# A change to a kernel

A Trainium2 kernel in raw Bass. Each change is traced through the code before it is run; then its result is given, and at the end why.

## The inputs

From the reference program:

~~~python
kernel_name = 'mk_xattn_seq_d2_seqx_r8_39a634'
~~~

The reference program's inputs, by name, type and shape:

~~~text
x: float32 [16, 64, 256]
ctx_2048: float32 [16, 64, 256]
mask_BxS2_bf1: bool [16, 64]
L0_xattn_w_qk: float32 [64, 64]
L0_xattn_w_v: float32 [64, 64]
L0_xattn_b_v: float32 [64]
L0_xattn_w_t: float32 [64, 64]
L0_xattn_b_t: float32 [64]
L1_xattn_ln1_w: float32 [256]
L1_xattn_ln1_b: float32 [256]
L1_xattn_q_w: float32 [256, 256]
L1_xattn_q_b: float32 [256]
L1_xattn_k_w: float32 [256, 256]
L1_xattn_k_b: float32 [256]
L1_xattn_v_w: float32 [256, 256]
L1_xattn_v_b: float32 [256]
L1_xattn_cproj_w: float32 [256, 256]
L1_xattn_cproj_b: float32 [256]
L1_xattn_ln2_w: float32 [256]
L1_xattn_ln2_b: float32 [256]
L1_xattn_fc_w: float32 [256, 1024]
L1_xattn_fc_b: float32 [1024]
L1_xattn_proj_w: float32 [1024, 256]
L1_xattn_proj_b: float32 [256]
~~~

## The kernel

This version passes the check below. Parts that the changes do not touch are left out, as marked.

~~~python
from contextlib import ExitStack
import concourse.bass as bass
from concourse import mybir
F32 = mybir.dt.float32
F32R = mybir.dt.float32r
U8 = mybir.dt.uint8
BF16 = mybir.dt.bfloat16
ALU = mybir.AluOpType
ACT = mybir.ActivationFunctionType
AX = mybir.AxisListType
P = 128
BANK = 512
EXP_LN_SET = 6
MASKED = -3.3895313892515355e38
LN_EPS = 1e-5
COLSUM_EPS = 1e-7
LN1_W, LN1_B, Q_B, K_B, V_B, LN2_W, LN2_B = range(0, 14, 2)
FC_B = 14
L0_BV, L0_BT = 22, 23
VEC_ROWS = 24
def xattn_two_layers(nc, A, out):
    B, C, D = A["x"].shape
    H = 16
    HD = D // H
    FF = A["L1_xattn_fc_w"].shape[1]
    N = B // 2
    HALVES = 2
    NH = N // HALVES
    TOK = NH * P
    G = D // P
    J = P // (2 * HD)
    HP = G * J
    M = FF // P
    SCALE = float(HD) ** -0.5
    W = BANK
    WPARTS = 2 * G * FF // W
    with ExitStack() as ctx:
        def sb(name, shape, dt=F32):
            return ctx.enter_context(nc.sbuf_tensor(name, shape, dt))
        def sem(name):
            return ctx.enter_context(nc.semaphore(name))
# ... lines 42 to 50 left out
        ones = sb("ones", [P, P])
# ... lines 52 to 59 left out
        wv = sb("wv", [P, G, D])
        wc = sb("wc", [P, G, D])
        wstage = sb("wstage", [P, 2, W])
        wfc = [sb("wfc_hi", [P, G, FF], F32R), sb("wfc_lo", [P, G, FF], F32R)]
        wpj = [sb("wpj_hi", [P, M, D], F32R), sb("wpj_lo", [P, M, D], F32R)]
        cproj_b = sb("cproj_b", [P, D])
        proj_b = sb("proj_b", [P, D])
        mask8 = sb("mask8", [P, N, C], U8)
        maskrow = sb("maskrow", [P, N, C], BF16)
        is_row = sb("is_row", [P, 2])
        select = sb("select", [P, 2, C], BF16)
        rows = sb("rows", [P, N, D])
        ys = sb("ys", [P, N, D])
# ... lines 73 to 82 left out
        csln = sb("csln", [P, D])
        csinv = sb("csinv", [P, D])
        mixn = sb("mixn", [P, D])
        rin = sb("rin", [P, 2, D])
        rout = sb("rout", [P, D])
        stats = sb("stats", [P, 2, 6])
        mv = sb("mv", [P, 2, 2])
        vareps = sb("vareps", [P, 2, 1])
        rstd = sb("rstd", [P, 2, 1])
        shift = sb("shift", [P, 2, 1])
        xn = sb("xn", [P, 2, D])
        x1T = sb("x1T", [P, G, TOK])
        queries = sb("queries", [P, G, N * P])
        probs = sb("probs", [P, 2, G * BANK])
        smax = sb("smax", [P, H])
        psums = sb("psums", [P, 2, H])
        pinv = sb("pinv", [P, 2, H])
        prT = sb("prT", [P, HP, P])
        hdT = sb("hdT", [P, G, P])
        hn = sb("hn", [P, 2, D])
        hidf = sb("hidf", [P, G, P])
        hidT = [sb("hidT_hi", [P, G, N * P], F32R), sb("hidT_lo", [P, G, N * P], F32R)]
        act_ff = ys[:, 0:4, :].rearrange("p (k a) d -> p k (a d)", k=2)
        ff = [sb("ff_hi", [P, M, TOK], F32R), sb("ff_lo", [P, M, TOK], F32R)]
        psum = ctx.enter_context(nc.psum_tensor("psum", [P, 8, BANK], F32))
        PROJ0, ENERGY, MIX, WTX, TURN, FILL = 0, 1, 3, 5, 6, 7
        MLP_BANKS = [4, 5, 4, 5]
        SETUP_WT, SETUP_GRAM, SETUP_WTV, SETUP_VEC0, SETUP_WTBV, SETUP_VEC = 6, 5, 3, 4, 4, 6
        PROBST, HEADS = 4, 6
# ... lines 112 to 115 left out
        w_loaded = {k: sem("w_loaded_" + k) for k in ("k", "v", "q", "c", "cb", "pb", "mask")}
        part_loaded = [sem("part_loaded0"), sem("part_loaded1")]
        diag_zeroed, ones_ready, ident_ready, zeros_ready = map(sem, ("diag_zeroed", "ones_ready", "ident_ready",
                                                                      "zeros_ready"))
        vec0_turned, vec0_ready, vec_turned, vec_ready, wt_turned, wt_ready = map(sem, (
            "vec0_turned", "vec0_ready", "vec_turned", "vec_ready", "wt_turned", "wt_ready"))
        bv_ready, gram_made, gram_ready, wtv_made, wtv_ready, wtbv_made, wtbv_ready = map(sem, (
            "bv_ready", "gram_made", "gram_ready", "wtv_made", "wtv_ready", "wtbv_made", "wtbv_ready"))
        mask_ready, mask_zeroed, is_row_ready, select_ready, parity_ready, keys_b_ready, stored = map(sem, (
            "mask_ready", "mask_zeroed", "is_row_ready", "select_ready", "parity_ready", "keys_b_ready",
                                                                   "stored"))
        S = {k: sem(k) for k in (
            "part_hi part_lo ctx_turned ctx_ready keys_made keys_ready values_made values_ready "
            "proj_made proj_ready energy_made energy_max energy_exp rowsum_inv scaled_u mixed wtx_made colsum_ln "
            "colsum_inv mix_normed relu_in relu_out x1_ready x1_stats x1_meanvar x1_vareps x1_rstd x1_normed x1_turned "
            "x1t_ready queries_made queries_ready x1_plus_bias scores_made scores_max scores_shifted "
            "probs_exp probs_sum probs_inv probs_ready probs_turned probst_ready heads_made heads_ready attn_made "
            "hidden_ready hid_stats hid_meanvar hid_vareps hid_rstd hid_shift hid_normed hid_turned hidf_ready hid_hi hid_lo "
            "hid_plus_bias fc_made gelu_ready ff_hi ff_lo mlp_made out_ready").split()}
        def wait(eng, name, count):
            if count > 0:
                eng.wait_ge(S[name], count)
        def bank(n):
            return psum[:, n, :]
        def halfbank(n, k):
            return psum[:, n, k * D:(k + 1) * D]
        def col(i):
            return vec[:, i:i + 1]
        def pairs(t, a, b):
            return t[2 * a:2 * b].rearrange("(n e) c m -> (e c) n m", e=2)
        LOADS = [(0, 1), (1, NH), (NH, N)]
        def landed(eng, sems, n):
            for (a, b), s in zip(LOADS, sems):
                if a <= n < b:
                    eng.wait_ge(s, 16)
        def part(c):
            if c < WPARTS // 2:
                g, b = c * W // FF, c % (FF // W)
                return wstage[:, c % 2, :], wfc[0][:, g, b * W:(b + 1) * W], wfc[1][:, g, b * W:(b + 1) * W]
            m = (c - WPARTS // 2) * (W // D)
            return (wstage[:, c % 2, :].rearrange("p (m n) -> p m n", n=D), wpj[0][:, m:m + W // D, :],
                    wpj[1][:, m:m + W // D, :])
        HEAD_HALVES = [slice(0, H // 2), slice(H // 2, H)]
        scores_ps = psum[:, 0:J, 0:G * P]
        probsT_ps = psum[:, PROBST:PROBST + 2, :].rearrange("p a (b t) -> p (a b) t", t=P)
        AT = N + 1
        STEPS = range(-1, AT + N + 3)
        UNITS = [(kind, h, i) for h in range(HALVES) for kind in ("ctx", "keys", "values") for i in range(2)]
        FILL_E = {0: 1}
        FILL_A = {-1: 0, 1: 3, 2: 5, 4: 6, 6: 7, AT + 2: 11}
        FILL_B = {0: 2, 1: 4, N - 1: 8}
        FILL_C = {N: 9, AT: 10}
        UNITS_BEFORE = [9, 11]
        WARM_UP = 6
        SPLIT = {1: 0, 2: 1, 3: 2, 4: 3, 5: 4, 6: 5, 7: 6, AT + 5: 7}
        MLP = {AT + 6.6: [("fc", 0), ("fc", 1)], AT + 7: [("fc", 2)], AT + 7.3: [("fc", 3)],
               AT + 7.6: [("fc", 4), ("fc", 5)], AT + 8: [("fc", 6)], AT + 8.3: [("fc", 7)], AT + 8.6: [("pj", 0)],
               AT + 9: [("pj", 1)], AT + 10: [("pj", 2)], AT + 10.6: [("pj", 3)]}
        def queries_bank(h, g):
            return FILL if g == 1 else (PROJ0, TURN)[h]
        def units(at, t):
            return [UNITS[at[t]]] if t in at else []
        block = ctx.enter_context(nc.Block())
        def load_vec(eng, layer, name, at, done):
            v = A[f"L{layer}_xattn_" + name]
            if layer == 0:
                dst = vec0_rows[at - L0_BV:at - L0_BV + 1, :].rearrange("r (e c) -> r e c", e=2)
                src = v.rearrange("(r o c) -> r o c", r=1, o=1).broadcast_to([1, 2, C])
            else:
                dst, src = vec_rows[at:at + v.shape[0] // P, :], v.rearrange("(r p) -> r p", p=P)
            eng.dma_start(dst, src).then_inc(done, 16)
        def load_twice(eng, name, w, done):
            src = A["L0_xattn_" + name].rearrange("(o c) m -> o c m", o=1).broadcast_to([2, C, C])
            eng.dma_start(w[:], src).then_inc(done, 16)
        def load_weight(eng, name, w, s):
            eng.dma_start(w[:], A["L1_xattn_" + name].rearrange("(g p) n -> p g n", p=P)).then_inc(w_loaded[s], 16)
        def load_pairs(eng, name, dst, sems, i):
            a, b = LOADS[i]
            eng.dma_start(dst[:, a:b, :], pairs(A[name], a, b)).then_inc(sems[i], 16)
        @block.sync
        def _(sp):
# ... lines 197 to 219 left out
            for n in range(N):
                wait(sp, "out_ready", n + 1)
                sp.dma_start(pairs(out, n, n + 1), rows[:, n:n + 1, :]).then_inc(stored, 16)
            sp.wait_ge(stored, N * 16)
        @block.gpsimd
        def _(pool):
            pool.memset(ones[:], 1.0).then_inc(ones_ready, 1)
            pool.wait_ge(ones_ready, 1)
            pool.affine_select(out=ident[:], in_=ones[:], compare_op=ALU.is_equal, fill=0.0, base=0,
                               pattern=[[-1, P]], channel_multiplier=1).then_inc(ident_ready, 1)
            load_vec(pool, 0, "b_v", L0_BV, vec0_loaded)
            load_vec(pool, 0, "b_t", L0_BT, vec0_loaded)
            pool.memset(half_power[:], -0.5).then_inc(zeros_ready, 1)
            pool.memset(uext[:], 1.0).then_inc(zeros_ready, 1)
            pool.memset(vals[:], 0.0).then_inc(zeros_ready, 1)
            pool.memset(mask8[:], 0).then_inc(mask_zeroed, 1)
            pool.wait_ge(mask_zeroed, 1)
            for j in range(J):
                pool.dma_start(mask8[32 * j:32 * j + 2, :, :], A["mask_BxS2_bf1"].rearrange(
                    "(n e) k -> e n k", e=2)).then_inc(w_loaded["mask"], 16)
            pool.wait_ge(zeros_ready, 3)
            def inverse_std(name, n):
                wait(pool, name + "_meanvar", n + 1)
                pool.tensor_scalar(vareps[:, n % 2, :], mv[:, n % 2, 1:2], LN_EPS, 1.0, ALU.add,
                                   ALU.mult).then_inc(S[name + "_vareps"], 1)
                wait(pool, name + "_vareps", n + 1)
                wait(pool, name + "_normed", n - 1)
                pool.tensor_tensor(rstd[:, n % 2, :], vareps[:, n % 2, :], half_power[:], ALU.pow).then_inc(S[name + "_rstd"], 1)
            def hidden_norm(n):
                inverse_std("hid", n)
                wait(pool, "hid_rstd", n + 1)
                pool.tensor_scalar(shift[:, n % 2, :], mv[:, n % 2, 0:1], rstd[:, n % 2, :], -1.0, ALU.mult,
                                   ALU.mult).then_inc(S["hid_shift"], 1)
            def low_part(c):
                wait(pool, "part_hi", c + 1)
                src, hi, lo = part(c)
                pool.tensor_tensor(lo, src, hi.bitcast(F32), ALU.subtract).then_inc(S["part_lo"], 1)
            def residual(n):
                wait(pool, "relu_out", n + 1)
                pool.tensor_tensor(rows[:, n, :], rows[:, n, :], rout[:], ALU.add).then_inc(S["x1_ready"], 1)
            def x1_plus_bias(n):
                if n == 0:
                    pool.wait_ge(w_loaded["cb"], 16)
                    pool.wait_ge(w_loaded["pb"], 16)
                wait(pool, "x1_normed", n + 1)
                pool.tensor_tensor(rows[:, n, :], rows[:, n, :], cproj_b[:], ALU.add).then_inc(S["x1_plus_bias"], 1)
            for t in STEPS:
                n = t
                if 0 <= n < N:
                    for e in range(2):
                        wait(pool, "rowsum_inv", 2 * n + e + 1)
                        wait(pool, "mixed", 2 * (n - 2) + e + 1)
                        for j in range(2):
                            pool.tensor_scalar(us[:, n % 2, e, j, :], uext[:, n % 2, j, e * C:e * C + P],
                                               rinv[:, n % 2, e, j:j + 1], 1.0, ALU.mult,
                                               ALU.mult).then_inc(S["scaled_u"], 1)
                if 0 <= t - 2 < N - 1:
                    residual(t - 2)
                if t == 0:
                    for name, w, s in (("cproj_b", cproj_b, "cb"), ("proj_b", proj_b, "pb")):
                        src = A["L1_xattn_" + name].rearrange("(o d) -> o d", o=1).broadcast_to([P, D])
                        pool.dma_start(w[:], src).then_inc(w_loaded[s], 16)
                if 0 <= t - 3 < N - 3:
                    inverse_std("x1", t - 3)
# ... lines 284 to 294 left out
                if 0 <= n < N:
                    wait(pool, "hid_hi", n + 1)
                    cols = slice(n * P, (n + 1) * P)
                    pool.tensor_tensor(hidT[1][:, :, cols], hidf[:], hidT[0][:, :, cols].bitcast(F32),
                                       ALU.subtract).then_inc(S["hid_lo"], 1)
                if 0 <= t - AT - 2 < N - 1:
                    hidden_norm(t - AT - 2)
                n = t - AT + 1
                if 0 <= n < N:
                    for i, k in enumerate(HEAD_HALVES):
                        wait(pool, "probs_inv", 2 * n + i + 1)
                        half = probs[:, n % 2, i * BANK:(i + 1) * BANK].rearrange("p (h k) -> p h k", k=C)
                        pool.tensor_tensor(half, half, pinv[:, n % 2, k].unsqueeze(2).broadcast_to([P, H // 2, C]),
                                           ALU.mult).then_inc(S["probs_ready"], 1)
                if t == N:
                    for n in range(N - 3, N):
                        x1_plus_bias(n)
                n = t - AT - 2
                if 0 <= n < N:
                    wait(pool, "hid_normed", n + 1)
                    pool.tensor_tensor(rows[:, n, :], rows[:, n, :], proj_b[:], ALU.add).then_inc(S["hid_plus_bias"], 1)
                if t > N and t in SPLIT:
                    low_part(SPLIT[t])
        def gelu(act, h, unit):
            k = M * h + unit[1]
            wait(act, "fc_made", k + 1)
            wait(act, "ff_lo", k - 1)
            act.activation(act_ff[:, k % 2, :], bank(k % 4), ACT.Gelu_apprx_tanh,
                           bias=col(FC_B + unit[1])).then_inc(S["gelu_ready"], 1)
        @block.scalar
        def _(act):
            load_twice(act, "w_qk", wqk, wqk_loaded)
            load_pairs(act, "ctx_2048", ys, y_loaded, 0)
            load_pairs(act, "ctx_2048", ys, y_loaded, 1)
            def identity(dst, src, bias, scale, done):
                act.activation(dst, src, ACT.Identity, bias=bias, scale=scale).then_inc(S[done], 1)
            def fill(unit):
                kind, h, i = unit
# ... lines 333 to 337 left out
                if kind == "keys":
                    wait(act, "keys_made", 2 * h + i + 1)
                    if h == i == 0:
                        act.wait_ge(keys_b_ready, G)
                    for a in range(2):
                        identity(keys[:, i, a, h * TOK:(h + 1) * TOK], bank(FILL), keys_b[:, i, a:a + 1],
# ... lines 344 to 354 left out
            def energy_exp(n, e):
                wait(act, "energy_max", 2 * n + e + 1)
                wait(act, "mixed", 2 * (n - 2) + e + 1)
                for j in range(2):
                    act.activation(att[:, n % 2, e, j, :], halfbank(ENERGY + e, j), ACT.Exp,
                                   bias=nmax[:, n % 2, e, j:j + 1],
                                   accum_out=rsum[:, n % 2, e, j:j + 1]).then_inc(S["energy_exp"], 1)
            act.add_instruction(mybir.InstLoadActFuncSet(name=nc.get_next_instruction_name(),
                                                         act_func_set_id=EXP_LN_SET, ins=[], outs=[]))
            def mlp_units(at):
                for u in MLP.get(at, []):
                    if u[0] == "fc":
                        gelu(act, 0, u)
            def relu(n):
                wait(act, "relu_in", n + 1)
                wait(act, "x1_ready", n)
                if n == 0:
                    act.wait_ge(vec0_ready, 1)
                act.activation(rout[:], rin[:, n % 2, :], ACT.Relu, bias=col(L0_BT)).then_inc(S["relu_out"], 1)
            def norm_weight(n):
                wait(act, "x1_turned", n + 1)
                wait(act, "queries_made", G * (n // NH))
                if n == 0:
                    act.wait_ge(vec_ready, 1)
                for g in range(G):
                    identity(x1T[:, g, (n % NH) * P:(n % NH + 1) * P], psum[:, TURN, g * P:(g + 1) * P],
                             col(LN1_B + g), col(LN1_W + g), "x1t_ready")
            def queries_bias(h, g):
                wait(act, "queries_made", G * h + g + 1)
                identity(queries[:, g, h * TOK:(h + 1) * TOK], bank(queries_bank(h, g)), col(Q_B + g), 1.0,
                         "queries_ready")
            for t in STEPS:
# ... lines 387 to 399 left out
                if 0 <= n < N:
                    wait(act, "mixed", 2 * n + 2)
                    for e in range(2):
                        act.activation(csln[e * C:(e + 1) * C, :],
                                       psum[(1 - e) * C:(2 - e) * C, MIX + n % 2, e * D:(e + 1) * D], ACT.Ln,
                                       bias=COLSUM_EPS).then_inc(S["colsum_ln"], 1)
                    wait(act, "colsum_ln", 2 * n + 2)
                    wait(act, "mix_normed", 2 * n)
                    act.activation(csinv[:], csln[:], ACT.Exp, scale=-1.0).then_inc(S["colsum_inv"], 1)
                for u in units(FILL_B, t):
                    fill(u)
# ... lines 411 to 421 left out
                    norm_weight(N - 3)
                if t == AT:
                    queries_bias(1, 0)
                n = t - AT - 1
                if 0 <= n < N:
                    wait(act, "heads_made", n + 1)
                    for g in range(G):
                        identity(hdT[:, g, :], psum[:, HEADS, g * P:(g + 1) * P], col(V_B + g), 1.0, "heads_ready")
                mlp_units(t)
                n = t - AT - 3
                if 0 <= n < N:
                    wait(act, "hid_turned", n + 1)
                    wait(act, "hid_lo", n)
                    for g in range(G):
                        identity(hidf[:, g, :], psum[:, FILL, g * P:(g + 1) * P], col(LN2_B + g), col(LN2_W + g),
                                 "hidf_ready")
                    wait(act, "hidf_ready", 2 * n + 2)
                    act.copy(hidT[0][:, :, n * P:(n + 1) * P], hidf[:]).then_inc(S["hid_hi"], 1)
                n = t - AT + 1
                if 0 <= n < N:
                    for i in range(2):
                        wait(act, "scores_shifted", 2 * n + i + 1)
                        half = probs[:, n % 2, i * BANK:(i + 1) * BANK]
                        act.activation(half, half, ACT.Exp, scale=SCALE).then_inc(S["probs_exp"], 1)
                mlp_units(t + 0.3)
                n = t - AT
                if 0 <= n < N:
                    wait(act, "probs_turned", n + 1)
                    for k in range(2):
                        half = prT[:, k * HP // 2:(k + 1) * HP // 2, :]
                        act.copy(half.rearrange("p a t -> p (a t)"), bank(PROBST + k)).then_inc(S["probst_ready"], 1)
                if t == AT:
                    queries_bias(1, 1)
                n = t - AT - 2
                if 0 <= n < N:
                    wait(act, "hid_shift", n + 1)
                    wait(act, "hid_turned", n - 1)
                    act.activation(hn[:, n % 2, :], rows[:, n, :], ACT.Identity, bias=shift[:, n % 2, :],
                                   scale=rstd[:, n % 2, :]).then_inc(S["hid_normed"], 1)
                mlp_units(t + 0.6)
            for m in range(M):
                gelu(act, 1, ("fc", m))
        @block.vector
        def _(dve):
            for w in (wtT, gram, wtvT):
                ins = dve.memset(w[:], 0.0)
            ins.then_inc(diag_zeroed, 1)
            dve.wait_ge(ident_ready, 1)
            dve.tensor_reduce(parity[:], ident[:].rearrange("p (j a d) -> p a j d", a=2, d=HD), AX.XY,
                              ALU.add).then_inc(parity_ready, 1)
            dve.tensor_reduce(is_row[:], ident[:].rearrange("p (j r) -> p r j", r=32)[:, 0:2, :], AX.X,
                              ALU.add).then_inc(is_row_ready, 1)
            dve.wait_ge(is_row_ready, 1)
            dve.tensor_copy(select[:], is_row[:].unsqueeze(2).broadcast_to([P, 2, C])).then_inc(select_ready, 1)
            dve.wait_ge(diag_zeroed, 1)
            def diagonal(dst, b, done):
                for e in range(2):
                    r = slice(e * C, (e + 1) * C)
                    dve.tensor_copy(dst[r, r], psum[r, b, 0:C]).then_inc(done, 1)
            dve.wait_ge(wt_turned, 1)
            diagonal(wtT, SETUP_WT, wt_ready)
            dve.wait_ge(gram_made, 1)
            diagonal(gram, SETUP_GRAM, gram_ready)
            dve.wait_ge(vec0_turned, 1)
            dve.tensor_copy(vec[:, L0_BV:VEC_ROWS], psum[:, SETUP_VEC0, 0:VEC_ROWS - L0_BV]).then_inc(vec0_ready, 1)
            dve.wait_ge(wtv_made, 1)
            diagonal(wtvT, SETUP_WTV, wtv_ready)
            dve.wait_ge(vec0_ready, 1)
            dve.tensor_scalar(bv_cols[:], ones[:], col(L0_BV), None, ALU.mult).then_inc(bv_ready, 1)
            def mean_var(name, n):
                dve.bn_stats(stats[:, n % 2, :], rows[:, n, :]).then_inc(S[name + "_stats"], 1)
                wait(dve, name + "_stats", n + 1)
                dve.bn_aggr(mv[:, n % 2, :], stats[:, n % 2, :]).then_inc(S[name + "_meanvar"], 1)
            def x1_mean_var(n):
                wait(dve, "x1_ready", n + 1)
                mean_var("x1", n)
            def rowsum_inv(n, e):
                wait(dve, "energy_exp", 2 * (2 * n + e + 1))
                wait(dve, "scaled_u", 4 * (n - 1))
                dve.reciprocal(rinv[:, n % 2, e, :], rsum[:, n % 2, e, :]).then_inc(S["rowsum_inv"], 1)
            def mix_normed(n):
                wait(dve, "colsum_inv", n + 1)
                for e in range(2):
                    dve.tensor_tensor(mixn[e * C:(e + 1) * C, :],
                                      psum[e * C:(e + 1) * C, MIX + n % 2, e * D:(e + 1) * D],
                                      csinv[e * C:(e + 1) * C, :], ALU.mult).then_inc(S["mix_normed"], 1)
            def relu_in(n):
                wait(dve, "mix_normed", 2 * n + 2)
                wait(dve, "wtx_made", n + 1)
                wait(dve, "relu_out", n - 1)
                dve.tensor_tensor(rin[:, n % 2, :], halfbank(WTX, 0), mixn[:],
                                  ALU.subtract).then_inc(S["relu_in"], 1)
            def sum_of_probs(n, i):
                wait(dve, "probs_exp", 2 * n + i + 1)
                half = probs[:, n % 2, i * BANK:(i + 1) * BANK].rearrange("p (h k) -> p h k", k=C)
                dve.tensor_reduce(psums[:, n % 2, HEAD_HALVES[i]], half, AX.X, ALU.add).then_inc(S["probs_sum"], 1)
            def inverse_of_sum(n, i):
                wait(dve, "probs_sum", 2 * n + i + 1)
                wait(dve, "probs_ready", 2 * (n - 1))
                dve.reciprocal(pinv[:, n % 2, HEAD_HALVES[i]],
                               psums[:, n % 2, HEAD_HALVES[i]]).then_inc(S["probs_inv"], 1)
            def high_part(c):
                dve.wait_ge(part_loaded[c % 2], 16 * (c // 2 + 1))
                src, hi, lo = part(c)
                dve.tensor_copy(hi, src).then_inc(S["part_hi"], 1)
            def x1_norm(n):
                wait(dve, "x1_rstd", n + 1)
                wait(dve, "x1_turned", n - 1)
                dve.tensor_scalar(xn[:, n % 2, :], rows[:, n, :], mv[:, n % 2, 0:1], rstd[:, n % 2, :], ALU.subtract,
                                  ALU.mult).then_inc(S["x1_normed"], 1)
            def hidden(n):
                wait(dve, "attn_made", n + 1)
                wait(dve, "x1_plus_bias", n + 1)
                dve.tensor_tensor(rows[:, n, :], halfbank(HEADS, 0), rows[:, n, :],
                                  ALU.add).then_inc(S["hidden_ready"], 1)
            def hidden_mean_var(n):
                wait(dve, "hidden_ready", n + 1)
                mean_var("hid", n)
            def split_ff(h, m):
                k = M * h + m
                wait(dve, "gelu_ready", k + 1)
                wait(dve, "mlp_made", NH * h)
                dve.tensor_copy(ff[0][:, m, :], act_ff[:, k % 2, :]).then_inc(S["ff_hi"], 1)
                wait(dve, "ff_hi", k + 1)
                dve.tensor_tensor(ff[1][:, m, :], act_ff[:, k % 2, :], ff[0][:, m, :].bitcast(F32),
                                  ALU.subtract).then_inc(S["ff_lo"], 1)
            def result(h, i):
                n = NH * h + i
                wait(dve, "mlp_made", n + 1)
                wait(dve, "hid_plus_bias", n + 1)
                dve.tensor_tensor(rows[:, n, :], halfbank(MLP_BANKS[i], 0), rows[:, n, :],
                                  ALU.add).then_inc(S["out_ready"], 1)
            def mlp_unit(h, unit):
                (split_ff if unit[0] == "fc" else result)(h, unit[1])
            for t in STEPS:
                n = t
                if 0 <= n < N:
                    for e in range(2):
                        wait(dve, "energy_made", 2 * n + e + 1)
                        wait(dve, "energy_exp", 2 * (2 * (n - 2) + e + 1))
                        dve.tensor_reduce(nmax[:, n % 2, e, :], bank(ENERGY + e).rearrange("p (j m) -> p j m", j=2),
                                          AX.X, ALU.max, negate=True).then_inc(S["energy_max"], 1)
                n = t + 1
                if 0 <= n < N:
                    wait(dve, "proj_made", n + 1)
                    dve.tensor_copy(gx[:, n % 2, :], halfbank(PROJ0, 0)).then_inc(S["proj_ready"], 1)
                    wait(dve, "scaled_u", 4 * (n - 1))
                    if n == 0:
                        dve.wait_ge(wtbv_made, 1)
                        dve.tensor_copy(wtbv[:], psum[:, SETUP_WTBV, 0:P]).then_inc(wtbv_ready, 1)
                        dve.wait_ge(wtbv_ready, 1)
                        dve.wait_ge(zeros_ready, 3)
                    dst = uext[:, n % 2, :, :].rearrange("p j (b c) -> p j b c", b=3)[:, :, 0:3:2, :]
                    dve.tensor_tensor(dst, halfbank(PROJ0, 1).rearrange("p (j b c) -> p j b c", j=2, b=2),
                                      wtbv[:].rearrange("p (b c) -> p b c", b=2).unsqueeze(1)
                                      .broadcast_to([P, 2, 2, C]), ALU.add).then_inc(S["proj_ready"], 1)
                if 0 <= t - 4 < N - 3:
                    x1_norm(t - 4)
# ... lines 580 to 589 left out
                if t == 0:
                    dve.wait_ge(vec_turned, 1)
                    dve.tensor_copy(vec[:, 0:L0_BV], psum[:, SETUP_VEC, 0:L0_BV]).then_inc(vec_ready, 1)
                    dve.wait_ge(parity_ready, 1)
                    dve.wait_ge(vec_ready, 1)
                    for g in range(G):
                        dve.tensor_scalar(keys_b[:, g, :], parity[:], col(K_B + g), None,
                                          ALU.mult).then_inc(keys_b_ready, 1)
                if 0 <= t < N and t in SPLIT:
                    high_part(SPLIT[t])
                if t == 5:
                    dve.wait_ge(w_loaded["mask"], 16 * J)
                    dve.tensor_scalar(maskrow[:], mask8[:], -1.0, -MASKED, ALU.add,
                                      ALU.mult).then_inc(mask_ready, 1)
                if t == N:
                    mix_normed(N - 1)
# ... lines 606 to 608 left out
                if 0 <= n < N:
# ... lines 610 to 619 left out
                    wait(dve, "scores_max", n + 1)
                    wait(dve, "probs_turned", n - 1)
                    for i, k in enumerate(HEAD_HALVES):
                        dve.tensor_tensor(probs[:, s, i * BANK:(i + 1) * BANK].rearrange("p (j i k) -> p j i k", j=2, k=C),
                                          scores_ps[:, 2 * i:2 * i + 2].rearrange("p j (i k) -> p j i k", k=C),
                                          smax[:, k].rearrange("p (j i) -> p j i", j=2).unsqueeze(3)
                                          .broadcast_to([P, 2, H // J, C]),
                                          ALU.subtract).then_inc(S["scores_shifted"], 1)
                    if t == N:
                        x1_norm(N - 1)
                n = t - AT + 1
                if 0 <= n < N:
                    sum_of_probs(n, 0)
                if 0 <= t - AT - 2 < N:
                    hidden_mean_var(t - AT - 2)
                if 0 <= n < N:
                    inverse_of_sum(n, 0)
                    sum_of_probs(n, 1)
                    inverse_of_sum(n, 1)
                for u in MLP.get(t, []):
                    mlp_unit(0, u)
                for u in MLP.get(t + 0.3, []):
                    mlp_unit(0, u)
                if 0 <= t - AT - 1 < N:
                    hidden(t - AT - 1)
# ... lines 645 to 653 left out
        def _(pe):
            def mm(dst, lhsT, rhs, start=True, stop=True):
                return pe.matmul(dst, lhsT, rhs, start=start, stop=stop)
            pe.wait_ge(ones_ready, 1)
# ... lines 658 to 676 left out
            def free_fill(i):
                if i > 0:
                    kind, h, k = UNITS[i - 1]
                    wait(pe, *{"ctx": ("ctx_ready", 2 * h + k + 1), "keys": ("keys_ready", 2 * (2 * h + k + 1)),
                               "values": ("values_ready", 4 * (2 * h + k + 1))}[kind])
            def fill(i):
# ... lines 683 to 694 left out
                if kind == "keys":
                    pe.wait_ge(w_loaded["k"], 16)
                    wait(pe, "ctx_ready", 2 * (h + 1))
                    for c in range(G):
                        ins = mm(bank(FILL), wk[:, c, k * P:(k + 1) * P], ctxT[:, c, :], c == 0, c == G - 1)
                    ins.then_inc(S["keys_made"], 1)
                if kind == "values":
                    pe.wait_ge(w_loaded["v"], 16)
                    for a in range(2):
                        tok = slice((2 * k + a) * P, (2 * k + a + 1) * P)
# ... lines 705 to 707 left out
            def mlp_unit(h, unit):
                kind, i = unit
                if kind == "fc":
                    k = M * h + i
                    if k < 4:
                        wait(pe, "scores_shifted", 2 * N)
                    wait(pe, "gelu_ready", k - 3)
                    wait(pe, "hid_lo", NH * (h + 1))
                    if k == 0:
                        wait(pe, "part_lo", WPARTS)
                    for c in range(G):
                        for a, b in ((0, 0), (0, 1), (1, 0)):
                            ins = mm(bank(k % 4), wfc[a][:, c, i * P:(i + 1) * P],
                                     hidT[b][:, c, h * TOK:(h + 1) * TOK], c == 0 and a + b == 0,
                                     c == G - 1 and (a, b) == (1, 0))
                    ins.then_inc(S["fc_made"], 1)
                else:
                    b0 = MLP_BANKS[i]
                    wait(pe, "probst_ready", 2 * N)
                    wait(pe, "out_ready", NH * h + i - 1)
                    for m in range(M):
                        if i == 0:
                            wait(pe, "ff_lo", M * h + m + 1)
                        for a, b in ((0, 0), (0, 1), (1, 0)):
                            ins = mm(halfbank(b0, 0), ff[a][:, m, i * P:(i + 1) * P], wpj[b][:, m, :],
                                     m == 0 and a + b == 0, m == M - 1 and (a, b) == (1, 0))
                    ins.then_inc(S["mlp_made"], 1)
            def wtx(n):
                wait(pe, "relu_in", n)
                mm(halfbank(WTX, 0), wtT[:], rows[:, n, :]).then_inc(S["wtx_made"], 1)
            def turn_x1(n):
                wait(pe, "x1_normed", n + 1)
                wait(pe, "x1t_ready", 2 * n)
                for g in range(G):
                    ins = pe.transpose(psum[:, TURN, g * P:(g + 1) * P], xn[:, n % 2, g * P:(g + 1) * P], ident[:])
                ins.then_inc(S["x1_turned"], 1)
            def make_queries(h, g):
                if h == 0:
                    pe.wait_ge(w_loaded["q"], 16)
                if g == 1:
                    free_fill(UNITS_BEFORE[h])
                wait(pe, "x1t_ready", 2 * NH * (h + 1))
                if (h, g) == (0, 0):
                    wait(pe, "proj_ready", 2 * N)
                for c in range(G):
                    ins = mm(bank(queries_bank(h, g)), wq[:, c, g * P:(g + 1) * P], x1T[:, c, :], c == 0, c == G - 1)
                ins.then_inc(S["queries_made"], 1)
            for t in STEPS:
# ... lines 756 to 768 left out
                if 0 <= n < N:
# ... lines 770 to 779 left out
                    if n == 0:
                        pe.wait_ge(bv_ready, 1)
                        mm(psum[:, SETUP_WTBV, 0:P], bv_cols[:], wtT[:]).then_inc(wtbv_made, 1)
                if t == 0:
                    pe.wait_ge(vec_loaded, 8 * 16)
# ... lines 785 to 809 left out
                if 0 <= n < N:
                    if n == 0:
                        wait(pe, "energy_exp", 4 * N)
                        wait(pe, "mix_normed", 2 * (N - 1))
                    wait(pe, "queries_ready", G * (n // NH + 1))
                    wait(pe, "keys_ready", 4 * (n // NH + 1))
                    wait(pe, "scores_shifted", 2 * n)
                    if n == 0:
                        pe.wait_ge(select_ready, 1)
                        pe.wait_ge(mask_ready, 1)
                    for j in range(J):
                        r = slice(32 * j, 32 * (j + 1))
# ... lines 822 to 841 left out
                if 0 <= n < N:
                    wait(pe, "probst_ready", 2 * (n + 1))
                    wait(pe, "values_ready", 4 * (n // 2 + 1))
                    wait(pe, "x1t_ready", 2 * N)
                    wait(pe, "hidden_ready", n)
                    wait(pe, "queries_ready", 2 * G)
                    for e in range(2):
                        for g in range(G):
                            for j in range(J):
                                ins = mm(psum[32 * j:32 * (j + 1), HEADS, g * P + e * C:g * P + (e + 1) * C],
                                         vals[:, n, e, g * J + j, :], prT[:, j * G + g, e * C:(e + 1) * C])
                    ins.then_inc(S["heads_made"], 1)
                for u in MLP.get(t, []):
                    mlp_unit(0, u)
                n = t - AT - 3
                if 0 <= n < N:
                    wait(pe, "hid_normed", n + 1)
                    wait(pe, "queries_ready", 2 * G)
                    wait(pe, "values_ready", 4 * 4)
                    wait(pe, "hidf_ready", 2 * n)
                    for g in range(G):
                        ins = pe.transpose(psum[:, FILL, g * P:(g + 1) * P], hn[:, n % 2, g * P:(g + 1) * P], ident[:])
                    ins.then_inc(S["hid_turned"], 1)
                for u in MLP.get(t + 0.3, []):
                    mlp_unit(0, u)
                n = t - AT
                if 0 <= n < N:
                    if n == 0:
                        wait(pe, "relu_in", N)
                    wait(pe, "probst_ready", 2 * n)
                    for i in range(HP):
                        wait(pe, "probs_ready", 2 * n + i // (HP // 2) + 1)
                        ins = pe.transpose(probsT_ps[:, i, :], probs[:, n % 2, i * P:(i + 1) * P], ident[:])
                    ins.then_inc(S["probs_turned"], 1)
                if t == AT:
                    make_queries(1, 1)
                n = t - AT - 1
                if 0 <= n < N:
                    if n == 0:
                        pe.wait_ge(w_loaded["c"], 16)
                    wait(pe, "heads_ready", 2 * (n + 1))
                    for c in range(G):
                        ins = mm(halfbank(HEADS, 0), hdT[:, c, :], wc[:, c, :], c == 0, c == G - 1)
                    ins.then_inc(S["attn_made"], 1)
                for u in MLP.get(t + 0.6, []):
                    mlp_unit(0, u)
            for m in range(M):
# ... lines 889 to 891 left out
_OUT = ((16, 64, 256), "float32")
def kernel(**inputs):
# ... lines 894 to 899 left out
    for name, a in inputs.items():
# ... lines 901 to 904 left out
        aps[name] = nc.dram_tensor(f"in_{name}_dram", a.shape, _mybir.dt.from_np(a.dtype), kind="ExternalInput").ap()
    out = nc.dram_tensor("out_0_dram", _OUT[0], _mybir.dt.from_np(_np.dtype(_OUT[1])), kind="ExternalOutput").ap()
# ... lines 907 to 910 left out
~~~

## The check

Each version is built for the chip and then run in the instruction-level simulator with its race detector on. The run must end, and the outputs must be finite and agree with the reference within bounds. A version can fail by a data race, a semaphore race, a deadlock, NaN or inf, wrong values, a read of memory that it has not written, or a refusal by the build. The simulator fills memory that was never written with NaN and refuses most reads of bytes that still belong to an earlier tile. The race detector takes semaphore waits and drains, with what follows from them, as order. Queue order serves between TensorE's matmuls and transposes, except in the row-tile case below; on another engine it does not order a compute instruction's write after an earlier compute instruction's read, whatever the distance. It also counts as data races, when nothing orders them, two engines on one PSUM bank and 32-partition quadrant, reads included; two matmuls from different row tiles of one tiling mode into one bank and quadrant; and two Pool instructions in which different Q7 cores both read or both write the same 16 partitions, the cores being counted from each operand's start partition. A wait on an engine's compute instruction covers its earlier compute instructions. Most reads of SBUF or PSUM bytes last written under another tensor's name are refused, padding included.

## Change 1, to the kernel above

~~~diff
--- before.py
+++ after.py
@@ -63,6 +63,7 @@
         wfc = [sb("wfc_hi", [P, G, FF], F32R), sb("wfc_lo", [P, G, FF], F32R)]
         wpj = [sb("wpj_hi", [P, M, D], F32R), sb("wpj_lo", [P, M, D], F32R)]
         cproj_b = sb("cproj_b", [P, D])
+        block_ones = sb("block_ones", [P, 2, HD])
         proj_b = sb("proj_b", [P, D])
         mask8 = sb("mask8", [P, N, C], U8)
         maskrow = sb("maskrow", [P, N, C], BF16)
@@ -89,17 +90,16 @@
         mv = sb("mv", [P, 2, 2])
         vareps = sb("vareps", [P, 2, 1])
         rstd = sb("rstd", [P, 2, 1])
-        shift = sb("shift", [P, 2, 1])
         xn = sb("xn", [P, 2, D])
         x1T = sb("x1T", [P, G, TOK])
         queries = sb("queries", [P, G, N * P])
         probs = sb("probs", [P, 2, G * BANK])
         smax = sb("smax", [P, H])
-        psums = sb("psums", [P, 2, H])
-        pinv = sb("pinv", [P, 2, H])
+        sums_ln, sums_inv = csln, csinv
         prT = sb("prT", [P, HP, P])
         hdT = sb("hdT", [P, G, P])
         hn = sb("hn", [P, 2, D])
+        vb_cols = hn[:, 0, :].rearrange("p (g t) -> p g t", g=G)
         hidf = sb("hidf", [P, G, P])
         hidT = [sb("hidT_hi", [P, G, N * P], F32R), sb("hidT_lo", [P, G, N * P], F32R)]
         act_ff = ys[:, 0:4, :].rearrange("p (k a) d -> p k (a d)", k=2)
@@ -121,16 +121,16 @@
             "vec0_turned", "vec0_ready", "vec_turned", "vec_ready", "wt_turned", "wt_ready"))
         bv_ready, gram_made, gram_ready, wtv_made, wtv_ready, wtbv_made, wtbv_ready = map(sem, (
             "bv_ready", "gram_made", "gram_ready", "wtv_made", "wtv_ready", "wtbv_made", "wtbv_ready"))
-        mask_ready, mask_zeroed, is_row_ready, select_ready, parity_ready, keys_b_ready, stored = map(sem, (
-            "mask_ready", "mask_zeroed", "is_row_ready", "select_ready", "parity_ready", "keys_b_ready",
+        block_ready, vb_cols_ready, vb_made, attn_b_ready, mask_ready, mask_zeroed, is_row_ready, select_ready, parity_ready, keys_b_ready, stored = map(sem, (
+            "block_ready", "vb_cols_ready", "vb_made", "attn_b_ready", "mask_ready", "mask_zeroed", "is_row_ready", "select_ready", "parity_ready", "keys_b_ready",
                                                                    "stored"))
         S = {k: sem(k) for k in (
             "part_hi part_lo ctx_turned ctx_ready keys_made keys_ready values_made values_ready "
             "proj_made proj_ready energy_made energy_max energy_exp rowsum_inv scaled_u mixed wtx_made colsum_ln "
             "colsum_inv mix_normed relu_in relu_out x1_ready x1_stats x1_meanvar x1_vareps x1_rstd x1_normed x1_turned "
             "x1t_ready queries_made queries_ready x1_plus_bias scores_made scores_max scores_shifted "
-            "probs_exp probs_sum probs_inv probs_ready probs_turned probst_ready heads_made heads_ready attn_made "
-            "hidden_ready hid_stats hid_meanvar hid_vareps hid_rstd hid_shift hid_normed hid_turned hidf_ready hid_hi hid_lo "
+            "probs_exp probs_turned probst_ready heads_made sums_ln sums_inv heads_ready attn_made "
+            "hidden_ready hid_stats hid_meanvar hid_vareps hid_rstd hid_normed hid_turned hidf_ready hid_hi hid_lo "
             "hid_plus_bias fc_made gelu_ready ff_hi ff_lo mlp_made out_ready").split()}
         def wait(eng, name, count):
             if count > 0:
@@ -248,8 +248,9 @@
             def hidden_norm(n):
                 inverse_std("hid", n)
                 wait(pool, "hid_rstd", n + 1)
-                pool.tensor_scalar(shift[:, n % 2, :], mv[:, n % 2, 0:1], rstd[:, n % 2, :], -1.0, ALU.mult,
-                                   ALU.mult).then_inc(S["hid_shift"], 1)
+                wait(pool, "hid_turned", n - 1)
+                pool.tensor_scalar(hn[:, n % 2, :], rows[:, n, :], mv[:, n % 2, 0:1], rstd[:, n % 2, :], ALU.subtract,
+                                   ALU.mult).then_inc(S["hid_normed"], 1)
             def low_part(c):
                 wait(pool, "part_hi", c + 1)
                 src, hi, lo = part(c)
@@ -259,7 +260,7 @@
                 pool.tensor_tensor(rows[:, n, :], rows[:, n, :], rout[:], ALU.add).then_inc(S["x1_ready"], 1)
             def x1_plus_bias(n):
                 if n == 0:
-                    pool.wait_ge(w_loaded["cb"], 16)
+                    pool.wait_ge(attn_b_ready, 1)
                     pool.wait_ge(w_loaded["pb"], 16)
                 wait(pool, "x1_normed", n + 1)
                 pool.tensor_tensor(rows[:, n, :], rows[:, n, :], cproj_b[:], ALU.add).then_inc(S["x1_plus_bias"], 1)
@@ -299,13 +300,6 @@
                                        ALU.subtract).then_inc(S["hid_lo"], 1)
                 if 0 <= t - AT - 2 < N - 1:
                     hidden_norm(t - AT - 2)
-                n = t - AT + 1
-                if 0 <= n < N:
-                    for i, k in enumerate(HEAD_HALVES):
-                        wait(pool, "probs_inv", 2 * n + i + 1)
-                        half = probs[:, n % 2, i * BANK:(i + 1) * BANK].rearrange("p (h k) -> p h k", k=C)
-                        pool.tensor_tensor(half, half, pinv[:, n % 2, k].unsqueeze(2).broadcast_to([P, H // 2, C]),
-                                           ALU.mult).then_inc(S["probs_ready"], 1)
                 if t == N:
                     for n in range(N - 3, N):
                         x1_plus_bias(n)
@@ -425,8 +419,12 @@
                 n = t - AT - 1
                 if 0 <= n < N:
                     wait(act, "heads_made", n + 1)
-                    for g in range(G):
-                        identity(hdT[:, g, :], psum[:, HEADS, g * P:(g + 1) * P], col(V_B + g), 1.0, "heads_ready")
+                    if n == 0:
+                        wait(act, "mix_normed", 2 * N)
+                    wait(act, "heads_ready", n)
+                    act.activation(sums_ln[:], halfbank(HEADS, 1), ACT.Ln).then_inc(S["sums_ln"], 1)
+                    wait(act, "sums_ln", n + 1)
+                    act.activation(sums_inv[:], sums_ln[:], ACT.Exp, scale=-1.0).then_inc(S["sums_inv"], 1)
                 mlp_units(t)
                 n = t - AT - 3
                 if 0 <= n < N:
@@ -452,12 +450,6 @@
                         act.copy(half.rearrange("p a t -> p (a t)"), bank(PROBST + k)).then_inc(S["probst_ready"], 1)
                 if t == AT:
                     queries_bias(1, 1)
-                n = t - AT - 2
-                if 0 <= n < N:
-                    wait(act, "hid_shift", n + 1)
-                    wait(act, "hid_turned", n - 1)
-                    act.activation(hn[:, n % 2, :], rows[:, n, :], ACT.Identity, bias=shift[:, n % 2, :],
-                                   scale=rstd[:, n % 2, :]).then_inc(S["hid_normed"], 1)
                 mlp_units(t + 0.6)
             for m in range(M):
                 gelu(act, 1, ("fc", m))
@@ -466,6 +458,9 @@
             for w in (wtT, gram, wtvT):
                 ins = dve.memset(w[:], 0.0)
             ins.then_inc(diag_zeroed, 1)
+            for b in range(2):
+                for d in range(2):
+                    dve.memset(block_ones[b * C:(b + 1) * C, d, :], float(b == d)).then_inc(block_ready, 1)
             dve.wait_ge(ident_ready, 1)
             dve.tensor_reduce(parity[:], ident[:].rearrange("p (j a d) -> p a j d", a=2, d=HD), AX.XY,
                               ALU.add).then_inc(parity_ready, 1)
@@ -509,17 +504,17 @@
                 wait(dve, "mix_normed", 2 * n + 2)
                 wait(dve, "wtx_made", n + 1)
                 wait(dve, "relu_out", n - 1)
+                if n == 0:
+                    dve.wait_ge(vb_made, 1)
+                    dve.wait_ge(w_loaded["cb"], 16)
+                    dve.tensor_tensor(cproj_b[:], halfbank(WTX, 1), cproj_b[:], ALU.add).then_inc(attn_b_ready, 1)
                 dve.tensor_tensor(rin[:, n % 2, :], halfbank(WTX, 0), mixn[:],
                                   ALU.subtract).then_inc(S["relu_in"], 1)
-            def sum_of_probs(n, i):
-                wait(dve, "probs_exp", 2 * n + i + 1)
-                half = probs[:, n % 2, i * BANK:(i + 1) * BANK].rearrange("p (h k) -> p h k", k=C)
-                dve.tensor_reduce(psums[:, n % 2, HEAD_HALVES[i]], half, AX.X, ALU.add).then_inc(S["probs_sum"], 1)
-            def inverse_of_sum(n, i):
-                wait(dve, "probs_sum", 2 * n + i + 1)
-                wait(dve, "probs_ready", 2 * (n - 1))
-                dve.reciprocal(pinv[:, n % 2, HEAD_HALVES[i]],
-                               psums[:, n % 2, HEAD_HALVES[i]]).then_inc(S["probs_inv"], 1)
+            def heads_normed(n):
+                wait(dve, "sums_inv", n + 1)
+                wait(dve, "attn_made", n)
+                dve.tensor_tensor(hdT[:].rearrange("p g t -> p (g t)"), halfbank(HEADS, 0), sums_inv[:],
+                                  ALU.mult).then_inc(S["heads_ready"], 1)
             def high_part(c):
                 dve.wait_ge(part_loaded[c % 2], 16 * (c // 2 + 1))
                 src, hi, lo = part(c)
@@ -595,6 +590,9 @@
                     for g in range(G):
                         dve.tensor_scalar(keys_b[:, g, :], parity[:], col(K_B + g), None,
                                           ALU.mult).then_inc(keys_b_ready, 1)
+                    for g in range(G):
+                        dve.tensor_scalar(vb_cols[:, g, :], ones[:], col(V_B + g), None,
+                                          ALU.mult).then_inc(vb_cols_ready, 1)
                 if 0 <= t < N and t in SPLIT:
                     high_part(SPLIT[t])
                 if t == 5:
@@ -628,14 +626,10 @@
                     if t == N:
                         x1_norm(N - 1)
                 n = t - AT + 1
-                if 0 <= n < N:
-                    sum_of_probs(n, 0)
+                if 0 <= t - AT - 1 < N:
+                    heads_normed(t - AT - 1)
                 if 0 <= t - AT - 2 < N:
                     hidden_mean_var(t - AT - 2)
-                if 0 <= n < N:
-                    inverse_of_sum(n, 0)
-                    sum_of_probs(n, 1)
-                    inverse_of_sum(n, 1)
                 for u in MLP.get(t, []):
                     mlp_unit(0, u)
                 for u in MLP.get(t + 0.3, []):
@@ -734,6 +728,12 @@
                     ins.then_inc(S["mlp_made"], 1)
             def wtx(n):
                 wait(pe, "relu_in", n)
+                if n == 0:
+                    pe.wait_ge(w_loaded["c"], 16)
+                    pe.wait_ge(vb_cols_ready, G)
+                    for c in range(G):
+                        ins = mm(halfbank(WTX, 1), vb_cols[:, c, :], wc[:, c, :], c == 0, c == G - 1)
+                    ins.then_inc(vb_made, 1)
                 mm(halfbank(WTX, 0), wtT[:], rows[:, n, :]).then_inc(S["wtx_made"], 1)
             def turn_x1(n):
                 wait(pe, "x1_normed", n + 1)
@@ -850,6 +850,11 @@
                             for j in range(J):
                                 ins = mm(psum[32 * j:32 * (j + 1), HEADS, g * P + e * C:g * P + (e + 1) * C],
                                          vals[:, n, e, g * J + j, :], prT[:, j * G + g, e * C:(e + 1) * C])
+                    if n == 0:
+                        pe.wait_ge(block_ready, 4)
+                    for j in range(J):
+                        ins = mm(psum[32 * j:32 * (j + 1), HEADS, D:2 * D], block_ones[:].rearrange("p b d -> p (b d)"),
+                                 prT[:, j * G:(j + 1) * G, :].rearrange("p g t -> p (g t)"))
                     ins.then_inc(S["heads_made"], 1)
                 for u in MLP.get(t, []):
                     mlp_unit(0, u)
@@ -870,16 +875,14 @@
                         wait(pe, "relu_in", N)
                     wait(pe, "probst_ready", 2 * n)
                     for i in range(HP):
-                        wait(pe, "probs_ready", 2 * n + i // (HP // 2) + 1)
+                        wait(pe, "probs_exp", 2 * n + i // (HP // 2) + 1)
                         ins = pe.transpose(probsT_ps[:, i, :], probs[:, n % 2, i * P:(i + 1) * P], ident[:])
                     ins.then_inc(S["probs_turned"], 1)
                 if t == AT:
                     make_queries(1, 1)
                 n = t - AT - 1
                 if 0 <= n < N:
-                    if n == 0:
-                        pe.wait_ge(w_loaded["c"], 16)
-                    wait(pe, "heads_ready", 2 * (n + 1))
+                    wait(pe, "heads_ready", n + 1)
                     for c in range(G):
                         ins = mm(halfbank(HEADS, 0), hdT[:, c, :], wc[:, c, :], c == 0, c == G - 1)
                     ins.then_inc(S["attn_made"], 1)
~~~

### Trace

1. Hunks in order.
- New SBUF tensor `block_ones` [P, 2, HD].
- `shift`, `psums`, `pinv` removed; `sums_ln, sums_inv` alias `csln, csinv`; `vb_cols` is a view of `hn[:, 0, :]`.
- New semaphores `block_ready`, `vb_cols_ready`, `vb_made`, `attn_b_ready`, `sums_ln`, `sums_inv`; `probs_sum`, `probs_inv`, `probs_ready`, `hid_shift` removed.
- Pool `hidden_norm` writes `hn` and increments `hid_normed`.
- Pool `x1_plus_bias(0)` waits on `attn_b_ready`.
- Pool scaling of `probs` removed.
- ScalarE: Ln of HEADS half 1, then Exp, replace the `hdT` identity.
- ScalarE `hn` block removed.
- DVE: four memsets of `block_ones`.
- DVE `relu_in(0)` adds WTX half 1 into `cproj_b`; `heads_normed` writes `hdT` from HEADS half 0.
- DVE writes `vb_cols` at t == 0.
- DVE loop calls `heads_normed`.
- PE `wtx(0)`: group into WTX half 1.
- PE: four sum matmuls into HEADS columns D:2D.
- PE transposes wait on `probs_exp`; the attention matmul waits `heads_ready` n + 1.

2. Sizes. B = 16, C = 64, D = 256, HD = 16, N = 8, G = 2, J = 4, HP = 8, AT = 9. WTX = 5, HEADS = 6, FILL = 7, PROBST = 4 and 5. SBUF change is small: `block_ones` adds 128 bytes a partition, the removed tensors free 264.

3. `block_ones`. Four memsets at partitions 0 and 64 cover both d values, 1.0 where b == d; `block_ready` reaches 4 and PE waits for 4 before the first read. As lhsT it is [128, 32]; rhs `prT[:, j*G:(j+1)*G, :]` is 256 columns; output is 32 partitions at 32j, columns 256:512. Shapes fit. `prT` partitions are (head of the pair, key), so output row (b, d), column (g, t) holds the sum over keys of head b in chunk j*G + g. The heads matmul puts the same chunk at partitions 32j, columns g*P + e*C, so sums and heads line up elementwise.

4. Does `start=True` on the sums spoil the heads in bank 6? The Trainium skill, page "PSUM — Partial Sum Buffer", states that a first matmul clears written-bits, not data. Every heads and sums matmul is start and stop alone, and the attention group starts afresh at c == 0. The data stays. `heads_made` now rides on the last sums matmul, which follows the heads matmuls in the PE queue.

5. Bank 6 chain for trip n. PE heads(n) waits `hidden_ready` n. ScalarE Ln waits `heads_made` n + 1; Exp waits `sums_ln` n + 1; DVE `heads_normed` waits `sums_inv` n + 1, so the Ln read of bank 6 has ended before the DVE read. PE attention waits `heads_ready` n + 1, now one increment a trip (1, 2, ..., 8). DVE `hidden(n)` waits `attn_made` n + 1. The bank passes from engine to engine by semaphore throughout. `hdT` is rewritten after `attn_made` n.

6. Reuse of `csln`, `csinv`. First trip: `mix_normed` 16 follows `colsum_inv` 8, so the last Exp read of `csln` and the last DVE read of `csinv` are complete. Trip n: `heads_ready` n follows `sums_inv` n, covering Exp(n-1) reading `sums_ln` and DVE reading `sums_inv`. The names are the same tensors. Each sum is positive where `smax` is a per-head maximum; the lines computing `smax` are left out.

7. `probs` reuse. The transposes wait `probs_exp` 2n + 1 then 2n + 2, the counts ScalarE gives. The DVE rewrite of slot s waits `probs_turned` n - 1, which covers the transposes and, through them, the Exp of trip n - 2. `prT` is rewritten after `probs_turned` n + 1; in the PE queue heads(n-1) with its sums precedes transposes(n) in step t = AT + n, and that increment covers them.

8. `vb_cols` and bank 5. DVE writes follow `vec_ready`; `ones` was ordered through `ident_ready`. PE waits `vb_cols_ready` 2 and `w_loaded["c"]`. The product lhsT[k, m] = vb[c*128 + k] gives vb @ wc on every row, the bias that `hdT` loses. The earlier content of bank 5 (SETUP_GRAM) was already ordered before `wtx(0)`, which wrote that bank. DVE waits `wtx_made` 1 before the new add, so PE has finished both halves; `wtx(1)` waits `relu_in` 1, which covers the earlier DVE add. Pool reads `cproj_b` after `attn_b_ready`. Pool writes `hn` slot 0 long after `vb_made`, through `attn_b_ready`. The `cb` DMA is issued by Pool at t = 0 after `scaled_u`(0); `relu_in(0)` comes after `mix_normed` 2, itself downstream of it. The position of the `wtx` call and of the `wc` load is left out.

9. `mv` slot reuse after moving the norm. `mean_var("hid", n + 2)` rewrites `mv` slot n % 2; Pool reads it in the new `tensor_scalar` of trip n, as the removed `shift` op did. DVE's write at t = AT + n + 4 follows `hidden(n+2)`, behind `attn_made` n + 3, issued by PE at t = AT + n + 3, after the transpose of trip n in that step, which waits `hid_normed` n + 1. That line closes it. `rstd` is guarded by `wait(pool, name + "_normed", n - 1)`.

10. Is `hid_normed` incremented eight times? The printed Pool call is `if 0 <= t - AT - 2 < N - 1`, trips 0 to 6. In the passing code ScalarE waited `hid_shift` 8 at n = 7, and only `hidden_norm` increments it, so a call `hidden_norm(7)` exists in lines that are left out. The range `N - 1` suggests it was moved on purpose; its place is not printed.

11. Can Pool wait on itself? In step t with n = t - AT - 2, `hidden_norm(n)` precedes `wait(pool, "hid_normed", n + 1)` for n = 0..6, so the count is met. For n = 7, step t = 18 holds that wait at its end; STEPS runs to t = 19. Lines 284 to 294 lie before it in the step body. In the passing code Pool's wait for `hid_normed` 8 at t = 18 needed ScalarE, which needed `hid_shift` 8 from Pool, so `hidden_norm(7)` already stood before that wait. The order holds. The new wait `hid_turned` n - 1: PE issues transpose n - 2 at t = AT + n + 1, needing `hid_normed` n - 1 and `hidf_ready` 2(n - 2), which needs `hid_lo` n - 3; Pool gives these in earlier steps.

12. Queue cycles on DVE at step t = AT + 1 + n. `heads_normed(n)` needs ScalarE Exp(n), needing PE heads(n), needing `hidden_ready` n (DVE, end of step t - 1) and `probst_ready` 2(n + 1) (ScalarE, step t - 1). Before it on DVE in step t stand the score ops; the PE score matmuls precede heads in the PE loop and wait `scores_shifted` 2n from an earlier trip. ScalarE's Ln stands where the old identity stood, with added waits on earlier trips only. Once gelu begins at t = 15.6, Ln and Exp alternate table sets; a load is placed by the compiler.

13. Pool write after read on `rows[:, n, :]`: the norm reads it, `hid_plus_bias` writes it after `wait(pool, "hid_normed", n + 1)`. Operands of the new Pool op are all SBUF, fp32, starting at partition 0, two pointer scalars of one dtype. DVE ops take one PSUM input each.

14. Weighing. No printed line gives an unordered access or an unmet count. The riskiest new access is the ScalarE Ln read of bank 6 beside the DVE read and the PE writes, closed by `wait(act, "heads_made", n + 1)`, `wait(dve, "sums_inv", n + 1)`, `wait(pe, "heads_ready", n + 1)` and `wait(pe, "hidden_ready", n)`. Remaining risk lies in the build accepting a two-pointer `tensor_scalar` on Pool, in the unprinted place of `wtx(0)`, and in the Ln/Exp reciprocal error. The version is expected to pass.

Verdict before the run: it passes the check (chance of passing: 72 in 100).

### Result

The version passed the check. It also gave the right result on a Trainium2 chip.

## Why change 1 passed

A near version failed with a data race:

~~~text
RaceCondition: Serialization hazard (Pool instruction with Q7 core 0 writing SBUF partitions 64-79 then Pool instruction with Q7 core 4 writing SBUF partitions 64-79): the earlier instruction is Pool instruction #20 and engine Pool is only synchronized with Pool instructions through #14 when the current instruction issues; two Q7 cores both reading, or both writing, the same 16 SBUF partitions at the same time can corrupt data and hang the Pool engine (seen on trn2 hardware). Make the Pool engine wait for the earlier instruction's completion before it issues the current one.
Earlier instruction:
[cut]
~~~

From that version to this one (the hunks that bear on the fault; one other is left out):

~~~diff
--- before.py
+++ after.py
@@ -233,5 +233,4 @@
             pool.memset(uext[:], 1.0).then_inc(zeros_ready, 1)
             pool.memset(vals[:], 0.0).then_inc(zeros_ready, 1)
-            pool.memset(block_ones[:], 0.0).then_inc(block_zeroed, 1)
             pool.memset(mask8[:], 0).then_inc(mask_zeroed, 1)
             pool.wait_ge(mask_zeroed, 1)
@@ -239,7 +238,4 @@
                 pool.dma_start(mask8[32 * j:32 * j + 2, :, :], A["mask_BxS2_bf1"].rearrange(
                     "(n e) k -> e n k", e=2)).then_inc(w_loaded["mask"], 16)
-            pool.wait_ge(block_zeroed, 1)
-            for b in range(2):
-                pool.memset(block_ones[b * C:(b + 1) * C, b, :], 1.0).then_inc(block_ready, 1)
             pool.wait_ge(zeros_ready, 3)
             def inverse_std(name, n):
@@ -463,4 +459,7 @@
                 ins = dve.memset(w[:], 0.0)
             ins.then_inc(diag_zeroed, 1)
+            for b in range(2):
+                for d in range(2):
+                    dve.memset(block_ones[b * C:(b + 1) * C, d, :], float(b == d)).then_inc(block_ready, 1)
             dve.wait_ge(ident_ready, 1)
             dve.tensor_reduce(parity[:], ident[:].rearrange("p (j a d) -> p a j d", a=2, d=HD), AX.XY,
@@ -853,5 +852,5 @@
                                          vals[:, n, e, g * J + j, :], prT[:, j * G + g, e * C:(e + 1) * C])
                     if n == 0:
-                        pe.wait_ge(block_ready, 2)
+                        pe.wait_ge(block_ready, 4)
                     for j in range(J):
                         ins = mm(psum[32 * j:32 * (j + 1), HEADS, D:2 * D], block_ones[:].rearrange("p b d -> p (b d)"),
~~~

The most fragile place was the filling of `block_ones`, whose b = 1 half starts at partition `b * C` = 64. The check counts Q7 cores from each operand's start partition. In the near version, `pool.memset(block_ones[b * C:(b + 1) * C, b, :], 1.0)` at b = 1 therefore has core 0 writing partitions 64-79, while a Pool op that starts at partition 0 has core 4 there. The message names that pair of cores, with Pool synchronized only through #14 and the earlier instruction #20. The text is cut. Core 0 on partitions 64-79 fits only a write that starts at partition 64, and the b = 1 memset is the only printed Pool compute write that does, so it is #20. The later one is likely a full-width Pool write such as the first `tensor_scalar` into `us`; no wait on `block_ready` is printed for Pool.

The rule comes from the message and the check. The Trainium skill, page "GPSIMD Engine Reference", says consecutive Pool instructions are no barrier between cores.

This version moves the fill to `dve.memset(block_ones[b * C:(b + 1) * C, d, :], float(b == d))`: four disjoint writes, no zeroing pass to order, and `pe.wait_ge(block_ready, 4)` before the read. The printed Pool compute ops all start at partition 0. The near version on a chip: not run.

The trace in hindsight. The forecast was right. Steps 1, 3 and 13 hold the deciding facts: DVE fills `block_ones` with count 4, and the new Pool op starts at partition 0. The trace never named the Q7 rule as the reason the engine of those memsets matters. Step 10 inferred `hidden_norm(7)` from left-out lines; step 11 placed it by argument from the passing code; steps 6, 8 and 12 leaned on the unprinted `smax` lines, the place of `wtx(0)` and the score matmuls. The result settles the three doubts of step 14: the build took the two-pointer `tensor_scalar` on Pool, `wtx(0)` caused no deadlock, and the Ln/Exp reciprocal stayed within bounds, on the chip as well.

To carry over. When a change adds a write to a partition slice that starts above 0, check which engine issues it: on Pool, count the Q7 cores from the operand's start partition and look for a wait or an explicit drain between it and every other Pool write, earlier or later, in which a different core writes the same 16 partitions.
